# Reordering the last expert's scale work around step 2 on VectorE and TensorE, and spreading TensorE's walk-word loads over the steps

A Trainium2 kernel in raw Bass, reviewed for correctness before it was run.

## The reference

~~~python
import numpy as np
import jax
import jax.numpy as jnp
def _softmax(x, axis=-1):
    return jax.nn.softmax(x, axis=axis)
def _gelu(x):
    return jax.nn.gelu(x, approximate=True)
def _silu(x):
    return jax.nn.silu(x)
def _sigmoid(x):
    return jax.nn.sigmoid(x)
def _layernorm(x, axis=-1, eps=1e-05):
    m = jnp.mean(x, axis=axis, keepdims=True)
    v = jnp.var(x, axis=axis, keepdims=True)
    return (x - m) / jnp.sqrt(v + eps)
def _scatter_add(tgt, idx, src, axis=0):
    return tgt.at[idx].add(src)
def _segment_sum(src, seg, n):
    return jax.ops.segment_sum(src, seg, n)
kernel_name = 'mk_flamingo_gated_d1_seqx_r4_e28f19'
def setup_inputs(seed: int=0):
    np.random.seed(seed)
    _w = jnp.asarray
    def _rec_inputs():
        import jax
        import jax.numpy as jnp
        _rk = jax.random.key(seed)
        x = -0.000125 + 0.9999 * jax.random.normal(jax.random.fold_in(_rk, 1), (4, 512, 512), jnp.float32)
        _lenS = 512 - jax.random.randint(jax.random.fold_in(_rk, 7), (4,), 0, max(1, 512 // 4) + 1, jnp.int32)
        _lenS2 = 512 - jax.random.randint(jax.random.fold_in(_rk, 8), (4,), 0, max(1, 512 // 4) + 1, jnp.int32)
        itok_BxS_13_99985 = jax.random.randint(jax.random.fold_in(_rk, 11), (4, 512), 13, 99986, jnp.int32)
        _ctx_2048P = jax.random.normal(jax.random.fold_in(_rk, 12), (4, 16, 512), jnp.float32)
        _ctx_2048c = jax.random.dirichlet(jax.random.fold_in(_rk, 512), 0.3 * jnp.ones((16,), jnp.float32), (4, 512))
        _ctx_2048t = jnp.einsum('bsk,bkd->bsd', _ctx_2048c, _ctx_2048P)
        _ctx_2048t = _ctx_2048t * jax.lax.rsqrt(jnp.mean(jnp.square(_ctx_2048t)) + 1e-12) * 0.953939
        ctx_2048 = 6.82029e-06 + 0.0200006 * (_ctx_2048t + 0.3 * jax.random.normal(jax.random.fold_in(_rk, 612), (4, 512, 512), jnp.float32))
        _g = jax.random.normal(jax.random.fold_in(_rk, 9001), (2, 1), jnp.float32)
        _g = jnp.sign(_g) * jnp.maximum(jnp.abs(_g), 1.0) + (_g == 0) * 1.0
        g_xattn = _g[0]
        g_ffn = _g[1]
        return (x, itok_BxS_13_99985, ctx_2048, g_xattn, g_ffn)
    x, itok_BxS_13_99985, ctx_2048, g_xattn, g_ffn = _rec_inputs()
    def _L0_xattn_setup():
        import jax, jax.numpy as jnp
        import numpy as np
        B, S, D = (4, 1024, 512)
        E = 4
        F = 2048 // E
        VOCAB = 25000
        key = jax.random.key(seed)
        k1, k2, k3, k4, k5 = jax.random.split(key, 5)
        hidden_states = jax.random.normal(k1, (B, S, D), dtype=jnp.float32)
        token_ids = jax.random.randint(k2, (B, S), 0, VOCAB, dtype=jnp.int64)
        Wg = jax.random.normal(k3, (E, F, D), dtype=jnp.float32) * 0.02
        Wu = jax.random.normal(k4, (E, F, D), dtype=jnp.float32) * 0.02
        Wd = jax.random.normal(k5, (E, D, F), dtype=jnp.float32) * 0.02
        return {'hidden_states': hidden_states, 'token_ids': token_ids, 'Wg': Wg, 'Wu': Wu, 'Wd': Wd}
    _L0_xattn_all = _L0_xattn_setup()
    _L0_xattn_in = {k: v for k, v in _L0_xattn_all.items() if k in ()}
    del _L0_xattn_all
    def _L0_ffn_setup():
        import jax, jax.numpy as jnp
        import numpy as np
        B, S, H, I = (1, 64, 512, 1536)
        def _quantized_matmul(x, w, scale):
            wq = w.astype(jnp.float8_e4m3fn).astype(x.dtype)
            y = jnp.einsum('bsi,io->bso', x, wq)
            return y * scale
        key = jax.random.key(seed)
        ks = jax.random.split(key, 7)
        return {'x': jax.random.normal(ks[0], (B, S, H), dtype=jnp.float32), 'gate_w': jax.random.normal(ks[1], (H, I), dtype=jnp.float32) * 0.02, 'up_w': jax.random.normal(ks[2], (H, I), dtype=jnp.float32) * 0.02, 'down_w': jax.random.normal(ks[3], (I, H), dtype=jnp.float32) * 0.02, 'gate_scale': jax.random.uniform(ks[4], (I,), dtype=jnp.float32, minval=0.5, maxval=1.5), 'up_scale': jax.random.uniform(ks[5], (I,), dtype=jnp.float32, minval=0.5, maxval=1.5), 'down_scale': jax.random.uniform(ks[6], (H,), dtype=jnp.float32, minval=0.5, maxval=1.5)}
    _L0_ffn_all = _L0_ffn_setup()
    _L0_ffn_in = {k: v for k, v in _L0_ffn_all.items() if k in ('gate_w', 'up_w', 'down_w', 'gate_scale', 'up_scale', 'down_scale')}
    del _L0_ffn_all
    return {'x': x, 'itok_BxS_13_99985': itok_BxS_13_99985, 'ctx_2048': ctx_2048, 'g_xattn': g_xattn, 'g_ffn': g_ffn, 'L0_ffn_gate_w': _L0_ffn_in['gate_w'], 'L0_ffn_up_w': _L0_ffn_in['up_w'], 'L0_ffn_down_w': _L0_ffn_in['down_w'], 'L0_ffn_gate_scale': _L0_ffn_in['gate_scale'], 'L0_ffn_up_scale': _L0_ffn_in['up_scale'], 'L0_ffn_down_scale': _L0_ffn_in['down_scale']}
def reference(x, itok_BxS_13_99985, ctx_2048, g_xattn, g_ffn, L0_ffn_gate_w, L0_ffn_up_w, L0_ffn_down_w, L0_ffn_gate_scale, L0_ffn_up_scale, L0_ffn_down_scale):
    import jax
    import jax.numpy as jnp
    def _L0_xattn_ref(hidden_states, token_ids, Wg, Wu, Wd):
        import jax, jax.numpy as jnp
        import numpy as np
        B, S, D = (4, 1024, 512)
        E = 4
        F = 2048 // E
        VOCAB = 25000
        tokens_per_expert = VOCAB // E
        tid = jnp.clip(token_ids, 0, VOCAB - 1)
        expert_ids = jnp.minimum(tid // tokens_per_expert, E - 1)
        out = jnp.zeros_like(hidden_states)
        for e in range(E):
            g = jax.nn.silu(jnp.einsum('bsd,fd->bsf', hidden_states, Wg[e]))
            u = jnp.einsum('bsd,fd->bsf', hidden_states, Wu[e])
            y = jnp.einsum('bsf,df->bsd', g * u, Wd[e])
            out = jnp.where((expert_ids == e)[..., None], y, out)
        return out
    def _L0_ffn_ref(x, gate_w, up_w, down_w, gate_scale, up_scale, down_scale):
        import jax, jax.numpy as jnp
        import numpy as np
        B, S, H, I = (1, 64, 512, 1536)
        def _quantized_matmul(x, w, scale):
            wq = w.astype(jnp.float8_e4m3fn).astype(x.dtype)
            y = jnp.einsum('bsi,io->bso', x, wq)
            return y * scale
        gate = jax.nn.silu(_quantized_matmul(x, gate_w, gate_scale))
        up = _quantized_matmul(x, up_w, up_scale)
        fuse = gate * up
        return _quantized_matmul(fuse, down_w, down_scale)
    x = x + jnp.tanh(g_xattn[0]) * _L0_xattn_ref(_layernorm(x, axis=-1), itok_BxS_13_99985, ctx_2048, ctx_2048, ctx_2048)
    x = x + jnp.tanh(g_ffn[0]) * _L0_ffn_ref(_layernorm(x, axis=-1), L0_ffn_gate_w, L0_ffn_up_w, L0_ffn_down_w, L0_ffn_gate_scale, L0_ffn_up_scale, L0_ffn_down_scale)
    return x
_drawn_inputs = setup_inputs
def setup_inputs(seed=0):
    import zlib
    import numpy as np
    out = dict(_drawn_inputs(seed))
    spreads = {}
    factors = {}
    for name, (base, spread) in spreads.items():
        noise = np.random.default_rng([zlib.crc32(name.encode()), seed]).standard_normal(out[name].shape)
        drawn = base * np.exp(spread * noise) if base else spread * noise
        out[name] = jnp.asarray(drawn.astype(out[name].dtype))
    for name, factor in factors.items():
        out[name] = (out[name] * factor).astype(out[name].dtype)
    return out
~~~

## The kernel before

This version passed the check below.

Parts that the change does not touch are left out, as marked.

~~~python
from contextlib import ExitStack
import concourse.bass as bass
from concourse import mybir
F32, F16, BF16, I32 = mybir.dt.float32, mybir.dt.float16, mybir.dt.bfloat16, mybir.dt.int32
ALU = mybir.AluOpType
ACT = mybir.ActivationFunctionType
AX = mybir.AxisListType
RMAX = bass.bass_isa.ReduceOp.max
ds = bass.ds
P = 128
LN_EPS = 1e-5
VOCAB, EXPERTS = 25000, 4
PER_EXPERT = VOCAB // EXPERTS
X_SCALE = 2.0 ** 11
POW2_MASK = 0x7F800000
FP8_STEP = 2.0 ** 20
FP8_FLOOR = FP8_STEP * 2.0 ** -6 * (1 + 2.0 ** -19)
def build(nc, x, token_ids, ctx, g_xattn, g_ffn, gate_w, up_w, down_w, gate_scale, up_scale, down_scale, out):
    B, S, D = x.shape
    TOK = B * S
    TILES = TOK // P
    E = ctx.shape[0]
    KC = D // P
    INNER = gate_w.shape[1]
    IC = INNER // P
    STEPS = TILES + E - 1
    GROUPS = TOK // 512
    TPG = TILES // GROUPS
    SLABS = 3 * IC
    EARLY = 21
    EARLY_NORMS = 18
    LATE_ORDER = ("g2", "d3", "g3", "d4", "g4", "g5", "d5", "g6", "g7", "d6", "d7", "d8", "d9", "d10", "d11")
    TURNS = {25: 11, 27: 12, 29: 13, 31: 14, 33: 15}
# ... lines 34 to 37 left out
    H_DMA = 4
    ROUNDS = TILES + STATS1_LEAD + STATS2_LAG
    PER_WORD = 8
    WORDS = -(-STEPS // PER_WORD)
# ... lines 42 to 49 left out
    with ExitStack() as stack:
        def sb(name, shape, dt):
            return stack.enter_context(nc.sbuf_tensor(name, shape, dt))
        def sem(name):
            return stack.enter_context(nc.semaphore(name))
        xs = sb("xs", [P, TILES, D], F32)
        M = sb("M", [P, E, 2, KC, 512], F16)
# ... lines 57 to 79 left out
        ones = sb("ones", [P, P], BF16)
        ones32 = sb("ones32", [P, P], F32)
        iota_q = sb("iota_q", [P, P], F16)
        tok_no = sb("tok_no", [P, TILES], F16)
# ... lines 84 to 111 left out
        e_quads = sb("e_quads", [P, (STEPS + 1) // 4], F32)
        e_words = sb("e_words", [P, WORDS], F32)
        walk = sb("walk", [P, WORDS], I32)
        y_step = sb("y_step", [P, STEPS], F32)
        z_step = sb("z_step", [P, STEPS], F32)
# ... lines 117 to 137 left out
        dsb = sb("dsb", [P, D], F32)
        part_ssq = sb("part_ssq", [P, E + 1], F32)
        m_sum = sb("m_sum", [P, E], F32)
        half_exp = sb("half_exp", [P, E], I32)
# ... lines 142 to 166 left out
        bank = [stack.enter_context(nc.psum_tensor(f"bank{i}", [P, 512], F32)) for i in range(8)]
        Z = [bank[0], bank[5]]
        XT = [bank[2], bank[4]]
        HT, Y, M0_SUM, SMALL = bank[1], bank[3], bank[4], bank[6]
        MT_FIRST = [bank[5], bank[7], bank[0], bank[1]]
        ACC = [bank[0], bank[1], bank[2], bank[3]]
        GATE = [bank[5], bank[7]]
        UP = [bank[6], bank[4]]
        M_SUM = 192
# ... lines 176 to 198 left out
        dsb_done = sem("dsb_done")
        ssq_done = sem("ssq_done")
        msum_done = sem("msum_done")
        mchain = sem("mchain")
        mscale_done = sem("mscale_done")
# ... lines 204 to 274 left out
        N_CONSTS = 17
# ... lines 276 to 313 left out
        def down_slab(c):
            return EARLY_NORMS + c if EARLY_NORMS + c < EARLY else EARLY + LATE_ORDER.index(f"d{c}")
        def walk_words(engine):
            engine.wait_ge(walk_done, 1)
            return [None] * WORDS
        def load_word(engine, words, i):
            words[i] = engine.value_load(walk[0:1, i:i + 1], min_val=0, max_val=4 ** PER_WORD - 1)
        def expert_of(words, s):
            return (words[s // PER_WORD] >> (2 * (s % PER_WORD))) & 3
        def quantised(lo):
            return 0 if lo < 2 or lo >= STEPS - 1 else 2 if lo in (7, 9, 12, 14, 16) else 1
# ... lines 325 to 409 left out
        def _(pool):
            g = nc.gpsimd
            g.memset(zero[:], 0.0).then_inc(consts, 1)
            g.memset(ones[:], 1.0).then_inc(consts, 1)
            g.memset(ones32[:], 1.0).then_inc(consts, 1)
            g.memset(mhalf[:], -0.5).then_inc(consts, 1)
            g.memset(ln_half[:], -0.5).then_inc(consts, 1)
# ... lines 417 to 419 left out
            g.iota(iota_q[:], pattern=[[1, P]], base=0, channel_multiplier=0,
                   allow_small_or_imprecise_dtypes=True).then_inc(consts, 1)
            g.iota(tok_no[:], pattern=[[1, TILES]], base=0, channel_multiplier=TILES,
                   allow_small_or_imprecise_dtypes=True).then_inc(consts, 1)
            g.iota(step128[:], pattern=[[P, STEPS]], base=0, channel_multiplier=0,
                   allow_small_or_imprecise_dtypes=True).then_inc(consts, 1)
            g.iota(step_pos[:], pattern=[[P, STEPS]], base=0, channel_multiplier=1,
                   allow_small_or_imprecise_dtypes=True).then_inc(consts, 1)
            g.memset(cge[:, 0], 0.0).then_inc(consts, 1)
            g.memset(cge[:, E], 1.0).then_inc(consts, 1)
# ... lines 430 to 583 left out
        def _(act):
            a = nc.scalar
            def squares(e, lo, hi, col, before):
                if lo == 0:
                    act.wait_ge(ctx_in[e], 16)
                if before:
                    act.wait_ge(ssq_done, before)
                first = SLABS - KC
                a.activation(W8[:, first + lo:first + hi, :].rearrange("p n i -> p (n i)"),
                             expert_rows(e)[:, lo:hi].rearrange("p r d -> p (r d)"), ACT.Square,
                             accum_out=part_ssq[:, col:col + 1]).then_inc(ssq_done, 1)
            def first_high():
                act.wait_ge(mscale_done, 1)
# ... lines 597 to 762 left out
            def group(g, first, last):
# ... lines 764 to 778 left out
                else:
                    for c in range(2):
                        gate_silu(g + 1, c)
                        fuse_high(g + 1, c)
            group(0, True, False)
            with act.Fori(1, GROUPS - 1) as gi:
                group(gi, False, False)
            group(GROUPS - 1, False, True)
        @block.vector
        def _(dve):
# ... lines 789 to 795 left out
            def expert_scales(lo, hi):
                c = slice(lo, hi)
                dve.wait_ge(msum_done, 1 if lo == 0 else 2 if lo == 1 else 3)
                src = M0_SUM[:, 0:1] if lo == 0 else SMALL[:, M_SUM + lo:M_SUM + hi]
                link(v.tensor_scalar(m_sum[:, c], src, 2.0 ** -40, 2.0 ** 80,
                                     ALU.max, ALU.min), mchain, mcount)
# ... lines 802 to 810 left out
                v.tensor_tensor(m_inv2[:, c], m_inv[:, c], m_inv[:, c], ALU.mult).then_inc(mscale_done, 1)
            def expert_y_scales(i, lo, hi):
                c = slice(lo, hi)
                if i == 0:
# ... lines 815 to 832 left out
            dve.wait_ge(counts_done, 1)
            total = SMALL[:, 64:128]
            link(v.tensor_tensor_scan(incl[:], ones64[:], total, 0.0, ALU.mult, ALU.add), sort_v, chained)
            link(v.tensor_tensor(base[:], incl[:], total, ALU.subtract), sort_v, chained)
            v.tensor_tensor(rank_e[:], SMALL[:, 0:64], base[:], ALU.add).then_inc(rank_read, 1)
            dve.wait_ge(rank_read, 1)
            link(v.tensor_tensor(rank_m[:], rank_e[:], onehot[:], ALU.mult), sort_v, chained)
# ... lines 840 to 854 left out
            def copy_order():
                dve.wait_ge(order_mm, 1)
                v.tensor_copy(order[:], SMALL[:, 128:128 + TILES]).then_inc(order_done, 1)
            copy_order()
            expert_scales(0, 1)
# ... lines 860 to 881 left out
            dve.wait_ge(sort_v, chained[0])
            dve.nop(nofuse=True).then_inc(e_of_done, 1)
            step_no(v.scalar_tensor_tensor(out=e_pairs[:], in0=e_of[:, 1::2], scalar=4.0, in1=e_of[:, 0::2],
                                           op0=ALU.mult, op1=ALU.add))
# ... lines 886 to 906 left out
            def aggregate(r, slot, lo, hi):
                dve.wait_ge(stats_done, r + 1)
                if not (isinstance(r, int) and r < STATS1_LEAD):
                    dve.wait_ge(ln_done, r - 1)
                dve.nop(nofuse=True)
                for i in range(lo, hi):
                    ins = v.bn_aggr(mv[:, slot, i, :], stats[:, slot, i, :])
                ins.then_inc(aggregated, 1)
                dve.wait_ge(aggregated, r + 1)
                dve.nop(nofuse=True)
                prepare(slot, lo, hi)
            def h_low(s, lo):
# ... lines 919 to 933 left out
            def zh_tables(i, experts, steps):
# ... lines 935 to 945 left out
                ins.then_inc(zh_tables_done, 1)
            def add_expert(s):
                dve.wait_ge(y_table_done, 1 if s < E - 1 else 2)
                dve.wait_ge(y_done, s + 1)
                dve.wait_ge(xn_done, min(s + 2, TILES))
                row = xs_tile((s - expert_of(words, s)) & (TILES - 1) if s else 0)
                v.scalar_tensor_tensor(out=row, in0=Y[:], scalar=y_step[:, s:s + 1], in1=row,
                                       op0=ALU.mult, op1=ALU.add).then_inc(x1_done, 1)
# ... lines 954 to 960 left out
            def norms_in():
                dve.wait_ge(scales_done, 1)
                dve.wait_ge(norm_done, EARLY_NORMS)
                v.tensor_copy(late_norms[:, 0:2 * KC], SMALL[:, 4 * KC * KC:4 * KC * KC + 2 * KC])
                norm_sums(SMALL, 0, 2)
            def ffn_norms(a0, a1):
                dve.wait_ge(norms_read, 1 + a0 // 2)
# ... lines 968 to 970 left out
                link(v.tensor_tensor(gu2[:, c], gu[:, c], gu[:, c], ALU.mult), fchain, fcount)
                link(v.tensor_tensor(b2[:, c], nn[:, c], gu2[:, c], ALU.mult), fchain, fcount)
                v.tensor_scalar(b2c[:, c], b2[:, c], 1e-30, 1e38, ALU.max, ALU.min).then_inc(b2_done, 1)
            def ffn_scales(i, a0, a1):
                c = slice(a0 * KC, a1 * KC)
                dve.wait_ge(binv_done, i + 1)
                link(v.tensor_scalar(f_scale[:, c].bitcast(I32), f_top[:, c].bitcast(I32), POW2_MASK, None,
                                     ALU.bitwise_and), fchain, fcount)
                dve.wait_ge(gates_done, 2)
                v.tensor_tensor(up_mul[:, c], up_mul0[:, c], f_scale[:, c], ALU.mult)
                v.reciprocal(f_inv[:, c], f_scale[:, c]).then_inc(fscale_done, 1)
            def round_stats(s, lo):
                if lo < 8 and lo % 2 == 0:
                    dve.wait_ge(gathered[3 + lo // 2], 32)
                if lo == 8:
                    dve.wait_ge(gathered[7], 64)
                first, last = (0 if lo + STATS1_LEAD < TILES else 1), (2 if lo >= STATS2_LAG else 1)
                slot = lo % 2
                if first == 0:
                    ins = tile_stats(slot, 0, s + STATS1_LEAD)
                if last == 2:
                    dve.wait_ge(x1_done, s - 2)
                    ins = tile_stats(slot, 1, s - STATS2_LAG)
                ins.then_inc(stats_done, 1)
                aggregate(s + STATS1_LEAD, slot, first, last)
            def expert_low(e):
                dve.wait_ge(m_split, e)
                for r in range(0, KC, 2):
                    v.scalar_tensor_tensor(out=expert_split(e)[:, r:r + 2, 1, :], in0=expert_rows(e)[:, r:r + 2, :],
                                           scalar=m_scale[:, e:e + 1], in1=expert_split(e)[:, r:r + 2, 0, :],
                                           op0=ALU.mult, op1=ALU.subtract).then_inc(mlow_done, 2)
            def product_h(s, lo):
                dve.wait_ge(silu_done, s + 1)
                if lo == 0:
                    scale = h_scale[:, 0:1]
                else:
                    dve.wait_ge(zh_tables_done, 1 if lo < E - 1 else 2)
                    if lo <= H_DMA:
                        dve.wait_ge(hT_done, s)
                    else:
                        dve.wait_ge(hlo_done, s)
                    scale = h_step[:, s:s + 1]
                v.scalar_tensor_tensor(out=h[:], in0=Z[lo % 2][:], scalar=scale, in1=silu_z[:],
                                       op0=ALU.mult, op1=ALU.mult).then_inc(h_done, 1)
            def hot_steps():
                v.tensor_tensor(step_hot[:], e_of[:, 0:STEPS].unsqueeze(1).to_broadcast([P, E, STEPS]),
                                iota_q[:, 0:E].unsqueeze(2).to_broadcast([P, E, STEPS]),
                                ALU.is_equal).then_inc(step_hot_done, 1)
            tile_stats(2, 0, 2).then_inc(stats_done, 1)
            aggregate(2, 2, 0, 1)
            words = walk_words(dve)
            load_word(v, words, 0)
            def step(s, lo):
                if lo < 2 or lo in (3, 4):
                    x1_low(s + 1)
                if lo == 4:
                    round_stats(3, 3)
                if lo == 0:
                    expert_scales(1, E - 1)
                    dve.wait_ge(gathered[2], 16)
                    tile_stats(3, 0, 3).then_inc(stats_done, 1)
                    aggregate(3, 3, 0, 1)
                if lo == 1:
                    expert_low(1)
                    h_low(0, 0)
                    round_stats(0, 0)
                    x1_low(3)
                if lo == 2:
                    round_stats(1, 1)
                    expert_scales(E - 1, E)
                    expert_y_scales(1, E - 1, E)
                    add_expert(0)
                if lo == 3:
                    expert_low(3)
                    h_low(s - 1, lo - 1)
                    add_expert(1)
                product_h(s, lo)
                if lo == 0:
                    hot_steps()
                    zh_tables(0, E - 1, slice(0, E - 1))
                    expert_y_scales(0, 0, E - 1)
                if 5 <= lo < TILES - 1:
                    x1_low(s + 1)
                if lo in (2, 4):
                    h_low(s - 1, lo - 1)
                if lo == STEPS - 1:
                    norms_in()
                    h_low(s, lo)
                    add_expert(s - 2)
                    ffn_norms(0, 2)
                if lo == 2:
                    zh_tables(1, E, slice(E - 1, STEPS))
                    v.tensor_copy(gs[:], SMALL[:, 160:160 + IC])
                    v.tensor_copy(us[:], SMALL[:, 176:176 + IC]).then_inc(scales_done, 1)
                if lo in (5, 6):
                    load_word(v, words, lo - 4)
                if lo == 3:
                    round_stats(2, 2)
                if lo == 4:
                    add_expert(2)
                if lo >= 4:
                    round_stats(s, lo)
                if H_DMA <= lo < STEPS - 1:
                    h_low(s, lo)
                for n in slabs_of(s, lo):
                    slab_big(n, slab_slot(n))
                if 5 <= lo < STEPS - 1:
                    add_expert(s - 2)
                if lo == 6:
                    dve.wait_ge(scales_done, 1)
                    v.tensor_scalar(gate_mul[:], gs[:], 1.0 / X_SCALE, None, ALU.mult)
                    v.tensor_scalar(up_mul0[:], us[:], 1.0 / X_SCALE, None, ALU.mult).then_inc(gates_done, 1)
            for s in range(STEPS):
                step(s, s)
            def late_stats(i):
                dve.wait_ge(x1_done, STEPS - 2 + i)
                tile_stats((STEPS + i) % 2, 1, TILES - 3 + i).then_inc(stats_done, 1)
                aggregate(STEPS + STATS1_LEAD + i, (STEPS + i) % 2, 1, 2)
            def late_sum(n):
                if n < SLABS:
                    slot = slab_slot(n)
                    dve.wait_ge(abs_done, n + 1)
                    dve.wait_ge(q_done, n)
                    v.scalar_tensor_tensor(out=w_sum[:], in0=w_big[:, slot], scalar=FP8_FLOOR, in1=ws[:, slot],
                                           op0=ALU.max, op1=ALU.add).then_inc(sum_done, 1)
            def late_round(n):
                if n < SLABS:
                    dve.wait_ge(sum_done, n + 1)
                    v.scalar_tensor_tensor(out=W8[:, n, :], in0=w_big[:, slab_slot(n)], scalar=FP8_FLOOR, in1=w_sum[:],
                                           op0=ALU.max, op1=ALU.subtract, reverse1=True).then_inc(q_done, 1)
            def unit_fuse(g, c):
                u = g * IC + c
                dve.wait_ge(up_done, u + 1)
                dve.wait_ge(sg_done, u + 1)
                if isinstance(g, int) and g == 0 and c % (2 * KC) == 0:
                    dve.wait_ge(fscale_done, 1 + c // (2 * KC))
                if not (isinstance(g, int) and g * IC + c < 2):
                    dve.wait_ge(fl_done, u - 1)
                v.scalar_tensor_tensor(out=fuse[:, c % 2, :], in0=UP[c % 2][:], scalar=up_mul[:, c:c + 1],
                                       in1=sg[:, c % 2, :], op0=ALU.mult, op1=ALU.mult).then_inc(fuse_done, 1)
            def half_unit_fuse(i):
                c = IC - 1
                dve.wait_ge(half_up, i + 1)
                dve.wait_ge(half_sg, i + 1)
                if i == 0:
                    dve.wait_ge(fl_done, (GROUPS - 1) * IC + c - 1)
                v.scalar_tensor_tensor(out=fuse[:, c % 2, half_tokens(i)], in0=UP[(c + i) % 2][:, half_tokens(i)],
                                       scalar=up_mul[:, c:c + 1], in1=sg[:, c % 2, half_tokens(i)], op0=ALU.mult,
                                       op1=ALU.mult).then_inc(half_fuse, 1)
            def half_unit_low(i):
                c = IC - 1
                dve.wait_ge(half_fh, i + 1)
                v.tensor_tensor(last_parts[:, 1, half_tokens(i)], fuse[:, c % 2, half_tokens(i)],
                                last_parts[:, 0, half_tokens(i)], ALU.subtract).then_inc(half_fl, 1)
            def unit_low(g, c):
                u = g * IC + c
                if not (isinstance(g, int) and g * IC + c < 2 or is_last_unit(g, c)):
                    dve.wait_ge(down_done, u - 1)
                dve.wait_ge(fh_done, u + 1)
                v.tensor_tensor(fuse_part(g, c, 1), fuse[:, c % 2, :], fuse_part(g, c, 0),
                                ALU.subtract).then_inc(fl_done, 1)
            ffn_scales(0, 0, 2)
            late_sum(EARLY)
            add_expert(STEPS - 2)
            late_round(EARLY)
            late_sum(EARLY + 1)
# ... lines 1137 to 1142 left out
            unit_low(0, 1)
            add_expert(STEPS - 1)
            def group(g, first, last):
                for c in range(2, IC - 1 if last else IC):
# ... lines 1147 to 1159 left out
                        ffn_norms(2, 3)
                        ffn_scales(1, 2, 3)
                    if first and c == IC - 2:
                        dve.wait_ge(dsc_in, 16)
                        dve.wait_ge(tanh_done, 2)
                        v.tensor_scalar(dsb[:], dsc[:], tgf[:, 0:1], None, ALU.mult).then_inc(dsb_done, 1)
                if last:
                    for i in range(2):
                        half_unit_fuse(i)
                        half_unit_low(i)
                else:
                    unit_fuse(g + 1, 0)
                    unit_low(g + 1, 0)
                for t in range(TPG):
                    if t < TPG - 1 or last:
                        dve.wait_ge(acc_done, g * (TPG - 1) + t + 1)
                    else:
                        dve.wait_ge(down_done, g * IC + IC)
                    if first and t == 0:
                        dve.wait_ge(dsb_done, 1)
                    v.tensor_tensor(slab_tile(g, t), ACC[t][:], dsb[:], ALU.mult).then_inc(acc_free, 1)
                    if last:
                        dve.wait_ge(acc_free, g * TPG + t + 1)
                        v.tensor_tensor(xs[:, g * TPG + t, :], xs[:, g * TPG + t, :], slab_tile(g, t),
                                        ALU.add).then_inc(added_last, 1)
                if not last:
                    unit_fuse(g + 1, 1)
                    unit_low(g + 1, 1)
            group(0, True, False)
            with dve.Fori(1, GROUPS - 1) as gi:
                group(gi, False, False)
            group(GROUPS - 1, False, True)
        @block.tensor
        def _(pe):
            t_ = nc.tensor
            def transpose4(dst, src, done):
                for k in range(KC):
                    ins = t_.matmul(dst[:, k * P:(k + 1) * P], src[:, k * P:(k + 1) * P], ident[:],
                                    is_transpose=True, start=(k == 0), stop=(k == KC - 1))
                ins.then_inc(done, 1)
            pe.wait_ge(consts, N_CONSTS)
            pe.wait_ge(onehot_done, 1)
            t_.matmul(SMALL[:, 0:64], below[:], onehot[:], start=True, stop=True)
            t_.matmul(SMALL[:, 64:128], ones[:], onehot[:], start=True, stop=True).then_inc(counts_done, 1)
            def first_turn(chunks):
                pe.wait_ge(ctx_in[0], 16)
                for k in chunks:
                    for r in range(KC):
                        ins = t_.matmul(MT_FIRST[k][:, r * P:(r + 1) * P], expert_rows(0)[:, r, k * P:(k + 1) * P],
                                        ident[:], is_transpose=True, start=(r == 0), stop=(r == KC - 1))
                    ins.then_inc(mT_done, 1)
            first_turn(range(KC // 2))
            pe.wait_ge(tile_tok_done, 1)
            pe.wait_ge(rank_read, 1)
            for c in range(TILES):
                if c % (TILES // 2) == 0:
                    pe.wait_ge(row_hot_done, c // (TILES // 2) + 1)
                if c == TILES - 3:
                    pe.wait_ge(last_hot_done, 1)
                ins = t_.matmul(SMALL[:, 128:128 + TILES], row_hot[:, c, :], tile_tok[:, c, :],
                                start=(c == 0), stop=(c == TILES - 1))
            ins.then_inc(order_mm, 1)
            pe.wait_ge(ssq_done, 1)
            t_.matmul(M0_SUM[:, 0:1], ones32[:], part_ssq[:, 0:1], start=True, stop=True).then_inc(msum_done, 1)
            first_turn(range(KC // 2, KC))
            for i in range(16):
                t_.matmul(XT[0][:], row_hot[:, 0, :], row_hot[:, 0:KC, :].rearrange("p c i -> p (c i)"),
                          start=True, stop=True)
            pe.wait_ge(order_done, 1)
            pe.wait_ge(xn_done, 1)
            transpose4(XT[0], xn, xT_done)
            def expert_block(e, part, k):
                if isinstance(e, int):
                    return M[:, e, part, k, :]
                return M[:, ds(e, 1), part, k, :].rearrange("p a f -> p (a f)")
            words = walk_words(pe)
            def z_operands(s, lo):
                e = expert_of(words, s) if lo else 0
                tile = (s - e) & (TILES - 1)
                return e + 1, [(x_tile(tile, lhs, k), expert_block(e, rhs, k))
                        for lhs, rights in ((0, (0, 1)), (1, (0,))) for k in range(KC) for rhs in rights]
            def turn_x(tile):
                if tile >= 2:
                    pe.wait_ge(xlo_done, tile - 1)
                pe.wait_ge(xn_done, tile + 1)
                transpose4(XT[tile % 2], xn, xT_done)
            def product_z(s, lo, matrices, operands):
                pe.wait_ge(m_ready, matrices)
                pe.wait_ge(xhi_done, min(s + 1, TILES))
                if lo >= 2:
                    pe.wait_ge(h_done, s - 1)
                for n, (lhs, rhs) in enumerate(operands):
                    if n == 2 * KC:
                        pe.wait_ge(xlo_done, min(s + 1, TILES))
                    if lo == 0 and n == 2 * KC:
                        turn_x(1)
                        pe.wait_ge(ssq_done, 4)
                        t_.matmul(SMALL[:, M_SUM + 1:M_SUM + E - 1], ones32[:], part_ssq[:, 1:E - 1], start=True,
                                  stop=False)
                        t_.matmul(SMALL[:, M_SUM + E - 2:M_SUM + E - 1], ones32[:], part_ssq[:, E:E + 1], start=False,
                                  stop=True).then_inc(msum_done, 1)
                    ins = t_.matmul(Z[lo % 2][:], lhs, rhs, start=(n == 0), stop=(n == 3 * KC - 1))
                ins.then_inc(z_done, 1)
            def turn_h(s, lo):
                pe.wait_ge(h_done, s + 1)
                if lo >= 1:
                    pe.wait_ge(hlo_done, s)
                transpose4(HT, h, hT_done)
            def product_y(s, lo):
                e = expert_of(words, s) if lo else 0
                if lo < H_DMA:
                    pe.wait_ge(hhi_done, s + 1)
                else:
                    pe.wait_ge(hT_in[lo % 2], h_turns(lo))
                if lo >= 1:
                    pe.wait_ge(x1_done, s)
                for k in range(KC):
                    for part in range(2):
                        t_.matmul(Y[:], hT[:, lo % 2, 0, k, :], expert_block(e, part, k),
                                  start=(k == 0 and part == 0), stop=False)
                if lo < H_DMA:
                    pe.wait_ge(hlo_done, s + 1)
                for k in range(KC):
                    ins = t_.matmul(Y[:], hT[:, lo % 2, 1, k, :], expert_block(e, 0, k), start=False,
                                    stop=(k == KC - 1))
                ins.then_inc(y_done, 1)
            def step(s, lo):
                if 1 <= lo < E:
                    turn_x(s + 1)
                product_z(s, lo, *z_next[0])
                if E <= lo < TILES - 1:
                    turn_x(s + 1)
                if lo in (2, 3):
                    product_y(s - 2, lo - 2)
                if 1 <= lo <= H_DMA:
                    turn_h(s - 1, lo - 1)
                if lo == 2:
                    pe.wait_ge(params_in, 64)
                    pe.wait_ge(mscale_done, 2)
                    t_.matmul(SMALL[:, 160:160 + IC], gs_rows[:], ident[0:IC, 0:IC], is_transpose=True, start=True,
                              stop=True)
                    t_.matmul(SMALL[:, 176:176 + IC], us_rows[:], ident[0:IC, 0:IC], is_transpose=True, start=True,
                              stop=True)
                for n in squared_of(s - 1, lo - 1) if lo >= 1 else ():
                    norms(n, n, n % 2, SMALL, KC * n)
                if lo < STEPS - 1:
                    z_next[0] = z_operands(s + 1, lo + 1)
                if lo == 2:
                    pe.wait_ge(ssq_done, E + 1)
                    t_.matmul(SMALL[:, M_SUM + E - 1:M_SUM + E], ones32[:], part_ssq[:, E - 1:E], start=True,
                              stop=True).then_inc(msum_done, 1)
                if lo >= 4:
                    product_y(s - 2, lo - 2)
            def norms(n, count, slot, dst, col):
                pe.wait_ge(sq_done, count + 1)
                if isinstance(n, int) and n == 0:
                    pe.wait_ge(scales_done, 1)
                for j in range(KC):
                    out_col = dst[:, col + j:col + j + 1] if isinstance(col, int) else dst[:, ds(col + j, 1)]
                    ins = t_.matmul(out_col, sq[:, slot, j * P:(j + 1) * P], ones[:, 0:1], start=True, stop=True)
                ins.then_inc(norm_done, 1)
            for i in range(WORDS):
                load_word(t_, words, i)
            z_next = [z_operands(0, 0)]
            for s in range(STEPS):
                step(s, s)
            def late_norms_of(c):
                pe.wait_ge(sg_done, c)
                for i in range(2):
                    norms(gu_slab(2, 2 + 2 * (c - 5) + i), EARLY_NORMS + 2 * (c - 5) + i, i, GATE[(c + 1) % 2], i * KC)
            def gate_or_up(g, c, which):
                a, j = c // KC, c % KC
                dst, first, free, done = ((GATE, 0, sg_done, gate_done), (UP, KC, fuse_done, up_done))[which]
                if not (isinstance(g, int) and g * IC + c < 2):
                    pe.wait_ge(free, g * IC + c - 1)
                for k in range(KC):
                    w = W8[:, gu_slab(a, first + k), j * P:(j + 1) * P]
                    for part in range(2):
                        ins = t_.matmul(dst[c % 2][:].rearrange("p (t i) -> p t i", t=TPG), w, x2_group(g, part, k),
                                        start=(k == 0 and part == 0), stop=(k == KC - 1 and part == 1))
                ins.then_inc(done, 1)
            def gate_up(g, c):
                if isinstance(g, int) and g == 0 and 6 <= c < 9:
                    pe.wait_ge(norm_read, c - 5)
                gate_or_up(g, c, 0)
                gate_or_up(g, c, 1)
            def down_tile(g, c, t):
                for part in range(2):
                    ins = t_.matmul(ACC[t][:], fuse_part(g, c, part)[:, t * P:(t + 1) * P], W8[:, down_slab(c), :],
                                    start=(c == 0 and part == 0), stop=(c == IC - 1 and part == 1))
                return ins
            def down(g, c):
                pe.wait_ge(fl_done, g * IC + c + 1)
                if isinstance(g, int) and g == 0:
                    pe.wait_ge(scaled, c + 1)
                for t in range(TPG):
                    if c == 0:
                        if isinstance(g, int) and g == 0:
                            pe.wait_ge(x1_done, STEPS)
                        else:
                            pe.wait_ge(acc_free, (g - 1) * TPG + t + 1)
                    ins = down_tile(g, c, t)
                    if c == IC - 1 and t < TPG - 1:
                        ins.then_inc(acc_done, 1)
                ins.then_inc(down_done, 1)
            x2_landed(pe, TPG - 1)
            gate_or_up(0, 0, 0)
            product_y(STEPS - 2, STEPS - 2)
            pe.wait_ge(norms_read, 1)
            gate_or_up(0, 0, 1)
            gate_up(0, 1)
            product_y(STEPS - 1, STEPS - 1)
            gate_up(0, 2)
            down(0, 0)
            down(0, 1)
            def group(g, first):
                for c in range(3 if first else 2, IC):
                    gate_up(g, c)
                    if first and 5 <= c < 8:
                        late_norms_of(c)
                    down(g, c - 1)
                if first:
                    x2_landed(pe, TILES - 1)
                gate_up(g + 1, 0)
                down(g, IC - 1)
                gate_up(g + 1, 1)
                down(g + 1, 0)
            group(0, True)
            with pe.Fori(1, GROUPS - 1) as gi:
                group(gi, False)
            g = GROUPS - 1
            for c in range(2, IC - 2):
# ... lines 1392 to 1394 left out
            def half_product(i, dst, first, done):
                a, j, c = (IC - 1) // KC, (IC - 1) % KC, IC - 1
                for k in range(KC):
                    w = W8[:, gu_slab(a, first + k), j * P:(j + 1) * P]
                    for part in range(2):
                        ins = t_.matmul(dst[(c + i) % 2][:, half_tokens(i)].rearrange("p (t i) -> p t i", t=2), w,
                                        x2_group(g, part, k)[:, 2 * i:2 * i + 2, :],
                                        start=(k == 0 and part == 0), stop=(k == KC - 1 and part == 1))
# ... lines 1403 to 1415 left out
_INS = ["x", "itok_BxS_13_99985", "ctx_2048", "g_xattn", "g_ffn", "L0_ffn_gate_w", "L0_ffn_up_w", "L0_ffn_down_w",
        "L0_ffn_gate_scale", "L0_ffn_up_scale", "L0_ffn_down_scale"]
def kernel(**inputs):
# ... lines 1419 to 1423 left out
    for name in _INS:
        a = np.ascontiguousarray(inputs[name])
        arrays["in_" + name] = a
        args.append(nc.dram_tensor("in_" + name, a.shape, mybir.dt.from_np(a.dtype), kind="ExternalInput").ap())
    args.append(nc.dram_tensor("out_0", inputs["x"].shape, mybir.dt.float32, kind="ExternalOutput").ap())
# ... lines 1429 to 1432 left out
~~~

## The change

The change shortens the critical path at the start of the expert walk. TensorE forms the last expert's sum of squares straight after the third Z product. VectorE adds the first expert output before it derives that expert's scales, and leaves the Y scales until the step's `product_h` has been issued. TensorE also loads only the first walk word before step 0, and the other two during steps 3 and 4, where they are still early enough.

~~~diff
--- before.py
+++ after.py
@@ -1036,11 +1036,10 @@
                     round_stats(0, 0)
                     x1_low(3)
                 if lo == 2:
                     round_stats(1, 1)
+                    add_expert(0)
                     expert_scales(E - 1, E)
-                    expert_y_scales(1, E - 1, E)
-                    add_expert(0)
                 if lo == 3:
                     expert_low(3)
                     h_low(s - 1, lo - 1)
                     add_expert(1)
@@ -1059,8 +1058,9 @@
                     add_expert(s - 2)
                     ffn_norms(0, 2)
                 if lo == 2:
                     zh_tables(1, E, slice(E - 1, STEPS))
+                    expert_y_scales(1, E - 1, E)
                     v.tensor_copy(gs[:], SMALL[:, 160:160 + IC])
                     v.tensor_copy(us[:], SMALL[:, 176:176 + IC]).then_inc(scales_done, 1)
                 if lo in (5, 6):
                     load_word(v, words, lo - 4)
@@ -1225,15 +1225,16 @@
             for i in range(16):
                 t_.matmul(XT[0][:], row_hot[:, 0, :], row_hot[:, 0:KC, :].rearrange("p c i -> p (c i)"),
                           start=True, stop=True)
             pe.wait_ge(order_done, 1)
+            words = walk_words(pe)
+            load_word(t_, words, 0)
             pe.wait_ge(xn_done, 1)
             transpose4(XT[0], xn, xT_done)
             def expert_block(e, part, k):
                 if isinstance(e, int):
                     return M[:, e, part, k, :]
                 return M[:, ds(e, 1), part, k, :].rearrange("p a f -> p (a f)")
-            words = walk_words(pe)
             def z_operands(s, lo):
                 e = expert_of(words, s) if lo else 0
                 tile = (s - e) & (TILES - 1)
                 return e + 1, [(x_tile(tile, lhs, k), expert_block(e, rhs, k))
@@ -1288,8 +1289,12 @@
                     turn_x(s + 1)
                 product_z(s, lo, *z_next[0])
                 if E <= lo < TILES - 1:
                     turn_x(s + 1)
+                if lo == 2:
+                    pe.wait_ge(ssq_done, E + 1)
+                    t_.matmul(SMALL[:, M_SUM + E - 1:M_SUM + E], ones32[:], part_ssq[:, E - 1:E], start=True,
+                              stop=True).then_inc(msum_done, 1)
                 if lo in (2, 3):
                     product_y(s - 2, lo - 2)
                 if 1 <= lo <= H_DMA:
                     turn_h(s - 1, lo - 1)
@@ -1301,14 +1306,12 @@
                     t_.matmul(SMALL[:, 176:176 + IC], us_rows[:], ident[0:IC, 0:IC], is_transpose=True, start=True,
                               stop=True)
                 for n in squared_of(s - 1, lo - 1) if lo >= 1 else ():
                     norms(n, n, n % 2, SMALL, KC * n)
+                if lo in (3, 4):
+                    load_word(t_, words, lo - 2)
                 if lo < STEPS - 1:
                     z_next[0] = z_operands(s + 1, lo + 1)
-                if lo == 2:
-                    pe.wait_ge(ssq_done, E + 1)
-                    t_.matmul(SMALL[:, M_SUM + E - 1:M_SUM + E], ones32[:], part_ssq[:, E - 1:E], start=True,
-                              stop=True).then_inc(msum_done, 1)
                 if lo >= 4:
                     product_y(s - 2, lo - 2)
             def norms(n, count, slot, dst, col):
                 pe.wait_ge(sq_done, count + 1)
@@ -1317,10 +1320,8 @@
                 for j in range(KC):
                     out_col = dst[:, col + j:col + j + 1] if isinstance(col, int) else dst[:, ds(col + j, 1)]
                     ins = t_.matmul(out_col, sq[:, slot, j * P:(j + 1) * P], ones[:, 0:1], start=True, stop=True)
                 ins.then_inc(norm_done, 1)
-            for i in range(WORDS):
-                load_word(t_, words, i)
             z_next = [z_operands(0, 0)]
             for s in range(STEPS):
                 step(s, s)
             def late_norms_of(c):
~~~

## The check

The check is the build for the chip, then a run in the instruction-level simulator with its race detector on. The run must end, and the outputs must be finite and agree with the reference within bounds. The ways it can end:

A. it passes
B. a data race: two accesses to the same memory (SBUF, PSUM or DRAM) that nothing orders, a PSUM bank conflict among them
C. a semaphore race: a wait that different increments can meet, or an increment or clear that is not ordered with a wait and can change what the wait sees
D. deadlock or hang: instructions wait on each other for ever, whether the build finds the cycle, the simulator stops, or the run times out
E. NaN or inf turns up in an output or on the way
F. wrong values: finite, but they differ from the reference by more than the check allows
G. a read of memory that was never written or still holds another tile's data, or an access out of bounds
H. the build refuses the kernel: no space, an operand or instruction that the hardware rules do not allow, or a check of the builder such as low-precision accumulation
I. the chip stops the program with an error

## The review, before the run

Sizes: TILES = 16, E = 4, STEPS = 19, PER_WORD = 8, WORDS = 3.

**Walk words on TensorE.** Steps 0–7 use word 0, steps 8–15 word 1 and steps 16–18 word 2. Word 1 is loaded at lo = 3 and first used by `z_operands(8, 8)` at lo = 7. Word 2 is loaded at lo = 4 and first used at lo = 15. `product_y` only looks backwards. The `walk_done` wait now precedes `transpose4(XT[0], xn, xT_done)`. This is safe if the walk needs no transposed x. It comes from the sort counts, which need only matmuls already issued. Its tail is in left-out lines, so a small hang risk stays.

**add_expert(0) earlier.** It needs `y_table_done` 1 (from lo = 0), `y_done` 1 and `xn_done` 2. `product_y(0)` needs `hhi_done` 1 and `hlo_done` 1, and `h_low(0, 0)` runs at DVE lo = 1. No cycle. `expert_y_scales(1, …)` still precedes `add_expert(3)` at lo = 5, the first to need `y_table_done` 2.

**Sum matmul earlier.** It now waits for `ssq_done` 5 before `product_y(0)` and `turn_h(1)`. If ScalarE's fifth `squares` sat behind the high part of h(1), this would hang. ScalarE's order is left out, so the risk is small but open. Its write to `SMALL[:, 195:196]` now precedes `pe.wait_ge(mscale_done, 2)`. DVE's earlier read of columns 193:195 is still ordered: `product_z(2)` waits for `h_done` 1, and `product_h(0)` follows the linked read in `expert_scales(1, E - 1)`.

**SMALL (bank 6), where the least trust belongs.** At lo = 2 TensorE also transposes `gs_rows` and `us_rows` into `SMALL[:, 160:172]` and `SMALL[:, 176:188]`. Neither transpose increments a semaphore.

Before the change the TensorE order was transposes, then the sum matmul with `.then_inc(msum_done, 1)`. DVE's `msum_done` ≥ 3 in `expert_scales(E - 1, E)` therefore covered the transposes too, and that ordered the later `v.tensor_copy(gs[:], SMALL[:, 160:160 + IC])`.

Now the third `msum_done` increment comes before `product_y(0)`, `turn_h(1)`, the `params_in` wait and the transposes. What DVE has waited for by the time of the copies:
- `msum_done` 3: the sum matmul, before the transposes.
- `y_done` 1 in `add_expert(0)`: `product_y(0)`, before them.
- `silu_done` 3 in `product_h(2)`: follows `product_z(2)`, before them.
- `hT_done` 2 in `product_h(2)`: `turn_h(1)`, still before them.
- `zh_tables` and `expert_y_scales` concern expert scale tables. No visible wait there names a later TensorE increment.

The next TensorE increments after the transposes belong to step 3. `norms(0)` cannot help, because it waits for `scales_done`, which these copies raise. So the `gs` and `us` copies read PSUM that TensorE writes with nothing ordering the pair.

A second pair in the same bank is also open. DVE reads `SMALL[:, 195:196]` in `expert_scales(E - 1, E)` after `add_expert(0)`. TensorE, past `product_y(0)` and `turn_h(1)`, is held from the transposes only by `params_in` and `mscale_done` ≥ 2. The second increment dates from lo = 0, so the transposes can write bank 6 during that read. The Trainium skill's PSUM page says a TensorE write and a VectorE access to one bank and quadrant collide even at different columns.

**Values.** In likely timing the two short transposes finish well before the copies. DVE still has `product_h(2)`, `h_low(1, 1)`, `zh_tables` and `expert_y_scales` ahead of them. The numbers would then come out right, and the race detector should object rather than the comparison. Had the copy run first, it would read never-written columns.

**Checked and safe.**
- PSUM flags: each SMALL write at lo = 2 is a complete group, so swapping them breaks no accumulation.
- `zh_tables(1, …)` before `expert_y_scales(1, …)` matches the order used at lo = 0.
- Increment totals are unchanged: `msum_done` 3, `mscale_done` 3, `scales_done` 1.
- Shapes, dtypes and arithmetic are untouched.

Chances: A 5%, B 84%, C 1%, D 5%, E 1%, F 1%, G 2%, H 0.5%, I 0.5%.

Forecast: B.

## The result

The version failed with a data race.

~~~text
PsumBankConflict: PSUM bank conflict (core 0): DVE READ(bank6) and the earlier PE WRITE(bank6) both use PSUM bank 6, partitions 0-31, and nothing orders them: the earlier instruction is PE instruction #128 and engine DVE is only synchronized with PE instructions through #122. Two engines may not access one 2048-byte PSUM bank within the same 32-partition quadrant at the same time, reads included and whether or not their bytes overlap (here partitions 0-127 on PE and 0-127 on DVE): the bank is one single-ported RAM per partition and the hardware does not arbitrate. On trn2 the NEFF runs to completion and NRT reports TRAINIUM_NC_ERROR_TYPE_PSUM_COLLISION (NRT_EXEC_COMPLETED_WITH_ERR, code 1004), a colliding read can return corrupted data and a colliding Activation or DVE write is mostly dropped; measured for every pairing of a PE write, an Activation read or write and a DVE read or write in one block, clean across quadrants and across banks. Order the two with a semaphore wait, or put them on different banks. (neuron-cc's scheduler fences such pairs, in a pass concourse does not run; Tile serializes the accesses to each PSUM bank.)
Prior Instruction I-3342 :  PE Matmult out=[dt.float32@bank6_set+176:[[512, 128], [1, 12]]] in=[dt.float32@ident_set:[[128, 12], [1, 12]], dt.float32@us_rows_set:[[128, 12], [1, 128]]] start_tensor_calc=True stop_tensor_calc=True is_transpose=True tile_size=(32, 128) tile_position=(0, 0) 
Current Instruction I-1672 : DVE TensorScalarPtr wait:S[msum_done]>=3 out=[dt.float32@m_sum_set+3:[[4, 128], [1, 1]]] in=[dt.float32@bank6_set+195:[[512, 128], [1, 1]], 0.0000000000009094947017729282, 1208925819614629200000000] op0=AluOpType.max reverse0=False op1=AluOpType.min reverse1=False apply_transpose=False is_tensor_scalar_addr=False is_scalar_tensor_tensor=False is_tensor_tensor_scan=False negate_second_output=False  update:S[mchain]++1
~~~

## The repair

A later version passed the same check. Against the failing version:

~~~diff
--- before.py
+++ after.py
@@ -1285,32 +1285,32 @@
                                     stop=(k == KC - 1))
                 ins.then_inc(y_done, 1)
             def step(s, lo):
                 if 1 <= lo < E:
                     turn_x(s + 1)
                 product_z(s, lo, *z_next[0])
                 if E <= lo < TILES - 1:
                     turn_x(s + 1)
                 if lo == 2:
+                    pe.wait_ge(params_in, 64)
+                    pe.wait_ge(mscale_done, 2)
+                    t_.matmul(SMALL[:, 160:160 + IC], gs_rows[:], ident[0:IC, 0:IC], is_transpose=True, start=True,
+                              stop=True)
+                    t_.matmul(SMALL[:, 176:176 + IC], us_rows[:], ident[0:IC, 0:IC], is_transpose=True, start=True,
+                              stop=True)
+                if lo == 2:
                     pe.wait_ge(ssq_done, E + 1)
                     t_.matmul(SMALL[:, M_SUM + E - 1:M_SUM + E], ones32[:], part_ssq[:, E - 1:E], start=True,
                               stop=True).then_inc(msum_done, 1)
                 if lo in (2, 3):
                     product_y(s - 2, lo - 2)
                 if 1 <= lo <= H_DMA:
                     turn_h(s - 1, lo - 1)
-                if lo == 2:
-                    pe.wait_ge(params_in, 64)
-                    pe.wait_ge(mscale_done, 2)
-                    t_.matmul(SMALL[:, 160:160 + IC], gs_rows[:], ident[0:IC, 0:IC], is_transpose=True, start=True,
-                              stop=True)
-                    t_.matmul(SMALL[:, 176:176 + IC], us_rows[:], ident[0:IC, 0:IC], is_transpose=True, start=True,
-                              stop=True)
                 for n in squared_of(s - 1, lo - 1) if lo >= 1 else ():
                     norms(n, n, n % 2, SMALL, KC * n)
                 if lo in (3, 4):
                     load_word(t_, words, lo - 2)
                 if lo < STEPS - 1:
                     z_next[0] = z_operands(s + 1, lo + 1)
                 if lo >= 4:
                     product_y(s - 2, lo - 2)
             def norms(n, count, slot, dst, col):
~~~

## Which parts matter

Each of these was run through the same check:

- only the part of the repair at lines 1294 to 1294 (from `pe.wait_ge(ssq_done, E + 1)`) of the failing version: failed with a data race, as before
- only the part of the repair at lines 1301 to 1307 (from `if lo == 2:`) of the failing version: read memory that it had not written, or went out of bounds ("RuntimeError: Attempt to read data for psum tensor bank6 (id: 7) accessed memory that's uninitialized")

## Why

**The fault.** The third `msum_done` increment no longer follows the `gs_rows` and `us_rows` transposes on TensorE. Two accesses to bank 6 (`SMALL`) lost the order that the increment had given them.

**Before the change.** At lo = 2 TensorE issued the transposes into `SMALL[:, 160:160 + IC]` and `SMALL[:, 176:176 + IC]`. Later in the same step it issued the sum matmul into column 195, which carries `.then_inc(msum_done, 1)`. The transposes raise no semaphore. Matmuls complete in program order, so VectorE's wait for `msum_done` ≥ 3 in `expert_scales(E - 1, E)` covered the transposes as well.

**After the change.** After `turn_x(3)`, TensorE's order at lo = 2 is:
1. `product_z`
2. the sum matmul (third `msum_done`)
3. `product_y(0)`, whose last matmul raises `y_done`
4. `turn_h(1)`, four matmuls since KC = 4
5. the two transposes

VectorE runs `add_expert(0)`, which waits for `y_done` ≥ 1. It then runs `expert_scales(E - 1, E)`, which reads `SMALL[:, 195:196]`.

**The numbers.** The reported write is PE #128, the `us_rows` transpose. Counting back over matmuls only, #127 is the `gs_rows` transpose, #123 to #126 are `turn_h(1)`, and #122 is the last matmul of `product_y(0)`. That matches "only synchronized with PE instructions through #122": VectorE's latest knowledge of TensorE is `y_done`.

**The other direction.** TensorE does not wait for the read either. Directly before the transposes its waits are `params_in` and `mscale_done` ≥ 2. That count is reached at lo = 0, through `expert_scales(0, 1)` and `expert_scales(1, E - 1)`. The third `mscale_done` increment comes at the end of the very chain that starts with the reported read. The `turn_h(1)` waits are met by VectorE work from lo = 1. So the transposes may land before, during or after the read. The columns differ (160–187 against 195), but bank and quadrants are the same.

**The repair.** It moves the two transposes and their two waits ahead of the sum matmul. `msum_done` ≥ 3 again implies that the transposes have finished, so the reported read is ordered. This is a real ordering and cures the fault. The `mscale_done` wait moves with the transposes, so they still follow the read of columns 193 and 194.

Both parts of the repair are needed, because together they are one move:
- With only the insertion at line 1294, the old transposes remain after the increment, and the race returns.
- With only the deletion at 1301 to 1307, nothing writes the columns, and a read of bank 6 finds uninitialised memory. The `gs` and `us` copies are the readers that fit.

**Lines with no part in it.** The later walk-word loads, the earlier `walk_words(pe)`, the earlier `add_expert(0)` and the later `expert_y_scales` all stay in the passing version. In the report, the early `add_expert(0)` accounts for how far VectorE had synchronised (#122).

**Not settled.** In the visible code the `gs` and `us` copies had also lost their order after the transposes. The run stopped at the earlier read, and parts of `h_low`, `zh_tables` and `expert_y_scales` are left out, so no run shows that second race. The repaired order covers those copies too.

## On a chip

Yes, if the two accesses overlap in time: the Trainium skill's PSUM page says that a TensorE write and a VectorE read of one bank and quadrant, even at disjoint columns, end the run with status 1004 and that the read mostly gets wrong data, which here could spoil the last expert's sum of squares. The page gives lower rates of wrong data for smaller footprints, and this read is a single column. The tool message agrees on code 1004 and says that a colliding read can return corrupted data. Whether they would overlap in this kernel's timing on a chip was not run.

## The review in hindsight

The forecast and the cause were right. The deciding step was asking what the third `msum_done` increment used to cover: "DVE's `msum_done` ≥ 3 in `expert_scales(E - 1, E)` therefore covered the transposes too". The review then listed the visible VectorE waits on TensorE's work up to the copies and found none that reached past `turn_h(1)`.

One flaw is the ranking. The `gs` and `us` copies were presented as the main fault, and the read of column 195 as "A second pair in the same bank is also open." The tool reported that second pair. In VectorE's code order `expert_scales(E - 1, E)` stands before `product_h`, and the copies come after it, so of the two pairs the read of column 195 comes first on VectorE. The review's details of that pair, including that only `params_in` and `mscale_done` ≥ 2 hold TensorE back, agree with the code, and the report's #122 fits them.

## What to carry to other kernels

When an instruction that raises a semaphore is moved earlier, list everything that stood before it on the same engine and now stands after it. Each of those may have had no semaphore of its own and may have relied on that increment. On PSUM make the list by bank and quadrant rather than by column: a reader of unrelated columns in the same bank and quadrant needs the order as well. In a repair that moves instructions, carry the waits that guard them along.
